# A change to a kernel

A Trainium2 kernel in Tile for eight cores. Each change is traced through the code before it is run; then its result is given, and at the end why.

## The inputs

From the reference program:

~~~python
kernel_name = 'mk_seq_postln_d1_jaxref_r4_80aa3b'
~~~

The reference program's inputs, by name, type and shape, before any split over the cores:

~~~text
L0_attn_x: bfloat16 [8, 512, 256]
L0_attn_ln1_w: bfloat16 [256]
L0_attn_ln1_b: bfloat16 [256]
L0_attn_Wqk: bfloat16 [64, 256]
L0_attn_bqk: bfloat16 [64]
L0_attn_Wv: bfloat16 [512, 256]
L0_attn_bv: bfloat16 [512]
L0_attn_Wg: bfloat16 [512, 256]
L0_attn_bg: bfloat16 [512]
L0_attn_Wo: bfloat16 [256, 512]
L0_attn_bo: bfloat16 [256]
L0_attn_ln2_w: bfloat16 [256]
L0_attn_ln2_b: bfloat16 [256]
L0_attn_gamma: bfloat16 [4, 64]
L0_attn_beta: bfloat16 [4, 64]
L0_attn_pos_emb: bfloat16 [65]
L0_ffn_Wfc_s: bfloat16 [256, 1024]
L0_ffn_bfc_s: bfloat16 [1024]
L0_ffn_Wproj_s: bfloat16 [1024, 256]
L0_ffn_bproj_s: bfloat16 [256]
L0_ffn_Wr: bfloat16 [256, 8]
L0_ffn_Wfc: bfloat16 [8, 256, 1024]
L0_ffn_bfc: bfloat16 [8, 1024]
L0_ffn_Wproj: bfloat16 [8, 1024, 256]
L0_ffn_bproj: bfloat16 [8, 256]
~~~

## The kernel

This version passes the check below.

~~~python
import contextlib
import numpy as np
import ml_dtypes
import concourse.bass as bass
from concourse import mybir
from concourse.libnrt import PhysicalAddress, get_dma_mask_from_physical, logical_to_physical_core_id
AF = mybir.ActivationFunctionType
OP = mybir.AluOpType
BF = mybir.dt.bfloat16
F32 = mybir.dt.float32
F16 = mybir.dt.float16
U32 = mybir.dt.uint32
I32 = mybir.dt.int32
E = mybir.EngineType
def _route(arm, rank):
    dst = logical_to_physical_core_id(arm.logical - arm.logical % 8 + rank, arm.node_id_4, trn_type="TRN2")
    return PhysicalAddress.from_phys(dst), get_dma_mask_from_physical(arm.pa.phys, dst)
def _arrivals(arm):
    phys = [logical_to_physical_core_id(arm.logical - arm.logical % 8 + r, arm.node_id_4, trn_type="TRN2") for r in range(8)]
    return sum(bin(get_dma_mask_from_physical(p, phys[0])).count("1") for p in phys[1:])
def input_shard_spec():
    return {"L0_attn_x": (("core_a", "core_b", "hbm"), None, None)}
def _consts():
    P = 128
    r = np.arange(P)
    ident = np.eye(P, dtype=np.float32)
    swap = np.where(r < 64, r, 64 + (r - 64 + 32) % 64)
    perm = np.zeros((P, P), np.float32)
    perm[swap, r] = 1.0
    ff = (r[:, None] % 64 == r[None, :] % 64).astype(np.float32)
    flip = np.zeros((P, P), np.float32)
    flip[r, (r // 64) * 64 + 63 - r % 64] = 1.0
    ones = np.ones((P, P), np.float32)
    ut = (r[:, None] < r[None, :]).astype(np.float32)
    half = 32
    pos = np.arange(512, dtype=np.float32)
    inv = (np.float32(10000.0) ** (-np.arange(half, dtype=np.float32) / np.float32(half))).astype(np.float32)
    sinu = pos[:, None] * inv[None, :]
    sin, cos = np.sin(sinu).T, np.cos(sinu).T
    cs = np.concatenate([cos, cos, -sin, sin], 0)
    one0 = np.zeros((P, P), np.float32)
    one0[0] = 1.0
    cen = np.eye(256, dtype=np.float32) - np.float32(1 / 256)
    cen = np.concatenate([cen[:P], cen[P:]], 1)
    a = np.concatenate([ident, perm, cen], 1).astype(ml_dtypes.bfloat16)
    b = np.concatenate([ff, flip, cs, ones, ut, one0], 1).astype(ml_dtypes.bfloat16)
    iota2 = np.broadcast_to(np.arange(512)[None], (P, 512))
    iotat = np.broadcast_to(np.arange(256)[None], (P, 256))
    aux = np.zeros((P, 4, 4))
    aux[:, :, 0] = r[:, None] + 128 * (np.arange(4) % 2)[None]
    h = np.concatenate([iota2, iotat, aux.reshape(P, 16)], 1).astype(np.float16)
    iota8 = np.broadcast_to(np.arange(8)[None], (P, 8))
    slotid = r[:, None] + 128 * (np.arange(8) % 4)[None]
    f = np.concatenate([iota8, slotid], 1).astype(np.float32)
    return a, b, h, f
def kernel(tc, ins, outs):
    nc = tc.nc
    out = outs[0]
    I = {k.replace("L0_attn_", "").replace("L0_ffn_", "f_"): v for k, v in ins.items()}
    cd = [nc.inline_tensor(v, name=f"k_consts{i}") for i, v in enumerate(_consts())]
    rdram = nc.dram_tensor("k_rel", [1, 128], BF)
    V, S, G, T = nc.vector, nc.scalar, nc.gpsimd, nc.tensor
    def row2(ap):
        return ap.rearrange("(r c) -> r c", c=128)
    with (
        tc.sbuf_pool(name="w", bufs=1) as wp,
        tc.sbuf_pool(name="sb", bufs=2) as sb,
        tc.psum_pool(name="ps", bufs=1) as ps,
        contextlib.ExitStack() as es,
    ):
        def W(shape, dt, name):
            return wp.tile(shape, dt, name=name)
        def mm(shape=(128, 512), dt=F32):
            return ps.tile(list(shape), dt, name="mm", tag="mm", bufs=4)
        def tp(shape=(128, 1024), dt=BF):
            return ps.tile(list(shape), dt, name="tp", tag="tp", bufs=2)
        def ac(shape=(128, 2, 256), dt=F32):
            return ps.tile(list(shape), dt, name="ac", tag="ac", bufs=2)
        es.enter_context(tc.manual_schedule())
        vecA = W([32, 128], BF, "vecA")
        V.memset(vecA[:], 0.0)
        lnw = W([32, 128], BF, "lnw")
        V.memset(lnw[:], 0.0)
        S.preload_act_table_set("sqrt_and_others")
        eps = W([128, 1], F32, "eps")
        V.memset(eps[:], 1e-5)
        wu = W([128, 512], BF, "wu")
        V.memset(wu[:], 0.0)
        neghalf = W([128, 4], F32, "neghalf")
        G.memset(neghalf[:], -0.5)
        brow = W([128, 512], BF, "brow")
        G.memset(brow[:], 0.0)
        q, q2, q3 = nc.sync, nc.scalar, nc.gpsimd
        x = W([128, 4, 256], BF, "x")
        ca = W([128, 768], BF, "ca")
        pe = W([1, 65], BF, "pe")
        wqk = W([128, 256], BF, "wqk")
        wv = W([128, 4, 256], BF, "wv")
        wg = W([128, 4, 256], BF, "wg")
        wo = W([128, 2, 512], BF, "wo")
        w2 = W([128, 256], BF, "w2")
        cb = W([128, 1152], BF, "cb")
        xs = I["x"][0].rearrange("(c p) d -> p c d", p=128)
        q.dma_start(out=x[:, 0:2, :], in_=xs[:, 0:2, :])
        q2.dma_start(out=x[:, 2:4, :], in_=xs[:, 2:4, :])
        q.dma_start(out=ca[:], in_=cd[0][:, :])
        q2.dma_start(out=lnw[0:2], in_=row2(I["ln1_w"]))
        q2.dma_start(out=lnw[2:4], in_=row2(I["ln1_b"]))
        q3.dma_start(out=w2[:], in_=I["ln2_w"][None, :].to_broadcast([128, 256]))
        q3.dma_start(out=pe[:], in_=I["pos_emb"][None, :])
        q.dma_start(out=wqk[:], in_=bass.AP(tensor=I["Wqk"], offset=0, ap=[[0, 2], [256, 64], [1, 256]]))
        q2.dma_start(out=vecA[0:1, 0:64], in_=I["bqk"][None, :])
        q.dma_start(out=wo[:], in_=I["Wo"].rearrange("(c p) d -> p c d", p=128))
        q.dma_start(out=vecA[1:5, 0:64], in_=I["gamma"][:, :])
        q.dma_start(out=vecA[5:9, 0:64], in_=I["beta"][:, :])
        ident, perm, cen = ca[:, 0:128], ca[:, 128:256], ca[:, 256:768].rearrange("p (k d) -> p k d", k=2)
        q.dma_start(out=wv[:], in_=I["Wv"].rearrange("(c p) d -> p c d", p=128))
        q.dma_start(out=vecA[17:19], in_=row2(I["bo"]))
        q.dma_start(out=vecA[13:17], in_=row2(I["bg"]))
        q.dma_start(out=wg[:], in_=I["Wg"].rearrange("(c p) d -> p c d", p=128))
        bvb = W([128, 512], BF, "bvb")
        q.dma_start(out=bvb[:], in_=I["bv"][None, :].to_broadcast([128, 512]))
        q.dma_start(out=cb[:], in_=cd[1][:, :])
        ff, flip, cs = cb[:, 0:128], cb[:, 128:256], cb[:, 256:768]
        ones, ut, one0 = cb[:, 768:896], cb[:, 896:1024], cb[:, 1024:1152]
        b2 = W([128, 256], BF, "b2")
        rel = W([1, 128], BF, "rel")
        vecB = W([88, 128], BF, "vecB")
        late = [lambda: q.dma_start(out=b2[:], in_=I["ln2_b"][None, :].to_broadcast([128, 256]))]
        q.dma_start(out=vecB[64:72], in_=row2(I["f_bfc_s"]))
        q.dma_start(out=vecB[0:64], in_=I["f_bfc"].rearrange("e (r c) -> (e r) c", c=128))
        q.dma_start(out=vecB[72:88], in_=I["f_bproj"].rearrange("e (r c) -> (e r) c", c=128))
        bps = W([128, 256], BF, "bps")
        q.dma_start(out=bps[:], in_=I["f_bproj_s"][None, :].to_broadcast([128, 256]))
        wr = W([128, 2, 8], BF, "wr")
        late[0]()
        q.dma_start(out=wr[:], in_=I["f_Wr"].rearrange("(c p) e -> p c e", p=128))
        ch = W([128, 784], F16, "ch")
        cf = W([128, 16], F32, "cf")
        iota, iotat, aux = ch[:, 0:512], ch[:, 512:768], ch[:, 768:784].rearrange("p (c a) -> p c a", c=4)
        iota8, slotid = cf[:, 0:8], cf[:, 8:16]
        every = [W([128, 8, 512], BF, f"every{h}") for h in range(2)]
        vg = W([128, 8, 512], BF, "vg")
        xga = W([128, 2, 2, 768], BF, "xga")
        yTa = W([128, 2, 2, 768], BF, "yTa")
        yte = [W([128, 2, 512], BF, f"yte{i}") for i in range(3)]
        def bn(c, src, st, mv):
            V.bn_stats(st[:, c, :], src)
            V.bn_aggr(mv[:, c, :], st[:, c, :])
        def rstd(mv, cs_):
            n = cs_.stop - cs_.start
            rs = sb.tile([128, n], F32, name="rs", bufs=8)
            G.tensor_scalar(rs[:], mv[:, cs_, 1], 1e-5, None, OP.add)
            G.tensor_tensor(rs[:], rs[:], neghalf[:, 0:n], OP.pow)
            return rs
        def sd(mv, cs_):
            n = cs_.stop - cs_.start
            r = sb.tile([128, n], F32, name="sd", bufs=8)
            S.activation(r[:], mv[:, cs_, 1], AF.Sqrt, bias=eps[:])
            return r
        def recip(r):
            V.reciprocal(r[:], r[:])
            return r
        def transp(dst, blocks, idn, eng):
            t = tp()
            for n, b in enumerate(blocks):
                T.transpose(t[:, 128 * n : 128 * n + 128], b, ident if idn is None else idn)
            eng(dst, t[:, : 128 * len(blocks)])
        def flat(t):
            return t[:].rearrange("p a b -> p (a b)")
        def warm(n):
            p = mm()
            for _ in range(n):
                T.matmul(p[:], wu[:, 0:128], wu[:], start=True, stop=True)
        warm(10)
        st = W([128, 4, 6], F32, "st1")
        mv = W([128, 4, 2], F32, "mv1")
        xn = W([128, 4, 256], BF, "xn")
        sds = []
        for h in range(2):
            for c in (2 * h, 2 * h + 1):
                bn(c, x[:, c, :], st, mv)
            sds.append(sd(mv, slice(2 * h, 2 * h + 2)))
        S.preload_act_table_set("silu_and_others")
        G.tensor_copy(rel[:], pe[:, 32:33].to_broadcast([1, 128]))
        G.tensor_copy(rel[:, 63:96], pe[:, 0:33])
        G.tensor_copy(rel[:, 31:63], pe[:, 32:0:-1])
        hank = W([128, 64], BF, "hank")
        wfc, wpj = [], []
        srcs = [(I["f_Wfc_s"], I["f_Wproj_s"])] + [(I["f_Wfc"][e], I["f_Wproj"][e]) for e in range(8)]
        for e in range(9):
            a = W([128, 2, 1024], BF, f"wfc{e}")
            if e == 0:
                q.dma_start(out=rdram[0:1, 0:128], in_=rel[:, 0:128])
            q.dma_start(out=a[:], in_=srcs[e][0].rearrange("(c p) h -> p c h", p=128))
            if e == 0:
                q.dma_start(out=hank[:], in_=bass.AP(tensor=rdram, offset=0, ap=[[0, 2], [1, 64], [1, 64]]))
                q.dma_start(out=cf[:], in_=cd[3][:, :])
                q.dma_start(out=ch[:], in_=cd[2][:, :])
            b = W([128, 8, 256], BF, f"wpj{e}")
            q.dma_start(out=b[:], in_=srcs[e][1].rearrange("(c p) h -> p c h", p=128))
            wfc.append(a)
            wpj.append(b)
        woT, woW = W([128, 4, 256], BF, "woT"), W([128, 4, 256], BF, "woW")
        def wot(jj):
            p = mm((128, 2, 256))
            for j in (2 * jj, 2 * jj + 1):
                for k in range(2):
                    T.matmul(p[:, j % 2, :], wo[:, k, 128 * j : 128 * j + 128], cen[:, k, :], start=k == 0, stop=k == 1)
            return p
        wqkT = W([128, 2, 128], BF, "wqkT")
        xT = W([128, 2, 512], BF, "xT")
        xtp = [ac((128, 512), BF) for k in range(2)]
        def xnorm(c):
            V.tensor_scalar(xn[:, c, :], x[:, c, :], mv[:, c, 0:1], sds[c // 2][:, c % 2 : c % 2 + 1], OP.subtract, OP.mult)
            for k in range(2):
                T.transpose(xtp[k][:, 128 * c : 128 * c + 128], xn[:, c, 128 * k : 128 * k + 128], ident)
        cL = W([128, 32], F32, "cL")
        t = tp()
        T.transpose(t[:, 0:32], lnw[:], ident[0:32, 0:32])
        tq = tp()
        for k in range(2):
            T.transpose(tq[:, 128 * k : 128 * k + 128], wqk[:, 128 * k : 128 * k + 128], perm)
        recip(sds[0])
        xnorm(0)
        xnorm(1)
        recip(sds[1])
        warm(2)
        xnorm(2)
        xnorm(3)
        V.tensor_copy(cL[:], t[:, 0:32])
        V.tensor_copy(flat(wqkT), tq[:, 0:256])
        V.tensor_scalar(xT[:, 0, :], xtp[0][:], cL[:, 0:1], cL[:, 2:3], OP.mult, OP.add)
        V.tensor_copy(vecA[0:9, 64:96], vecA[0:9, 32:64])
        V.tensor_copy(vecA[0:9, 96:128], vecA[0:9, 0:32])
        S.activation(xT[:, 1, :], xtp[1][:], AF.Identity, scale=cL[:, 1:2], bias=cL[:, 3:4])
        wop = [wot(0)]
        u_ps = ac((128, 512))
        for k in range(2):
            T.matmul(u_ps[:], wqkT[:, k, :], xT[:, k, :], start=k == 0, stop=k == 1)
        cA = W([128, 32], F32, "cA")
        t = tp()
        T.transpose(t[:, 0:32], vecA[:], ident[0:32, 0:32])
        V.tensor_copy(cA[:], t[:, 0:32])
        wvT = W([128, 2, 512], BF, "wvT")
        transp(flat(wvT), [wv[:, j, 128 * k : 128 * k + 128] for k in range(2) for j in range(4)], None, V.tensor_copy)
        u = W([128, 512], BF, "u")
        S.activation(u[:], u_ps[:], AF.Silu, bias=cA[:, 0:1])
        wgT = W([128, 2, 512], BF, "wgT")
        transp(flat(wgT), [wg[:, j, 128 * k : 128 * k + 128] for k in range(2) for j in range(4)], None, S.copy)
        bob = W([128, 2], BF, "bob")
        G.tensor_copy(bob[:], cA[:, 17:19])
        TT = {}
        def head(h, eng=V):
            tt = W([128, 512], BF, f"T{h}")
            eng.tensor_scalar(tt[:], u[:], cA[:, 1 + h : 2 + h], cA[:, 5 + h : 6 + h], OP.mult, OP.add)
            eng.tensor_tensor(tt[:], tt[:], cs, OP.mult)
            TT[h] = tt
        v = vg[:, 0:4, :]
        gT = vg[:, 4:8, :]
        def val(c):
            p = mm()
            for k in range(2):
                T.matmul(p[:], xT[:, k, 128 * c : 128 * c + 128], wvT[:, k, :], start=k == 0, stop=k == 1)
            return p
        def val2(c, p):
            vb = sb.tile([128, 512], F32, name="vb")
            V.tensor_tensor(vb[:], p[:], bvb[:], OP.add)
            S.activation(v[:, c, :], vb[:], AF.Silu)
        def gate(j):
            p = mm()
            for k in range(2):
                T.matmul(p[:], wgT[:, k, 128 * j : 128 * j + 128], xT[:, k, :], start=k == 0, stop=k == 1)
            S.activation(gT[:, j, :], p[:], AF.Silu, bias=cA[:, 13 + j : 14 + j])
        head(2)
        head(1, G)
        bias = W([128, 128], F32, "bias")
        G.memset(bias[:], -1e30)
        vp = [val(0), val(1)]
        kf = W([128, 512], BF, "kf")
        kfp = ac((128, 512))
        T.matmul(kfp[:], ff, TT[2][:], start=True, stop=True)
        S.copy(kf[:], kfp[:])
        val2(0, vp[0])
        head(3)
        S.copy(woT[:, 0:2, :], wop[0][:])
        wop.append(wot(1))
        bop = tp((128, 256), F32)
        for k in range(2):
            T.matmul(bop[0:1, :], bob[:, k : k + 1], cen[:, k, :], start=k == 0, stop=k == 1)
        S.copy(brow[0:1, 0:256], bop[0:1, :])
        G.tensor_tensor(brow[0:1, 256:512], brow[0:1, 0:256], w2[0:1, :], OP.mult)
        vp.append(val(2))
        lk = W([128, 4, 128], BF, "lk")
        aos = {}
        def ln_bias(c, pool):
            aos[c] = pool((128, 256), F32)
            T.matmul(aos[c][:], one0, brow[:, 0:256], start=True, stop=False)
        p = mm()
        for c in range(4):
            s_ = slice(128 * c, 128 * c + 128)
            T.matmul(p[:, s_], TT[3][:, s_], ff, start=True, stop=True)
        val2(1, vp[1])
        S.copy(flat(lk), p[:])
        vp.append(val(3))
        ln_bias(0, ac)
        ln_bias(1, ac)
        head(0)
        S.copy(woT[:, 2:4, :], wop[1][:])
        w2b = w2[:, None, :].to_broadcast([128, 2, 256])
        G.tensor_tensor(woW[:, 0:2, :], woT[:, 0:2, :], w2b, OP.mult)
        G.tensor_tensor(woW[:, 2:4, :], woT[:, 2:4, :], w2b, OP.mult)
        val2(2, vp[2])
        val2(3, vp[3])
        gate(0)
        bp = tp((128, 64), F32)
        T.matmul(bp[:], flip, hank[:], start=True, stop=True)
        V.tensor_copy(bias[0:64, 0:64], bp[0:64])
        V.tensor_copy(bias[64:128, 64:128], bp[64:128])
        p = mm()
        for c in range(4):
            s_ = slice(128 * c, 128 * c + 128)
            T.matmul(p[:, s_], kf[:, s_], TT[0][:, s_], start=True, stop=True)
        z = W([128, 4, 128], F32, "z")
        V.scalar_tensor_tensor(z[:], p[:].rearrange("p (a b) -> p a b", a=4), 1.0 / 64, bias[:, None, :].to_broadcast([128, 4, 128]), OP.mult, OP.add)
        at = W([128, 4, 128], BF, "at")
        V.scalar_tensor_tensor(at[:], z[:], 0.0, z[:], OP.max, OP.mult)
        gate(1)
        kvp = mm()
        for c in range(4):
            T.matmul(kvp[:], lk[:, c, :], v[:, c, :], start=c == 0, stop=c == 3)
        kv = W([128, 512], BF, "kv")
        S.mul(kv[:], kvp[:], 1.0 / 512)
        gate(2)
        gate(3)
        t = tp()
        T.transpose(t[:, 0:88], vecB[:], ident[0:88, 0:88])
        cB = W([128, 88], F32, "cB")
        S.copy(cB[:], t[:, 0:88])
        S.preload_act_table_set("sqrt_and_others")
        gd = W([128, 4, 512], BF, "gd")
        def attend(h):
            s_ = slice(256 * h, 256 * h + 256)
            for jj in range(2):
                p = mm((128, 2, 256))
                for i in range(2):
                    j = 2 * jj + i
                    T.matmul(p[:, i, :], kv[:, 128 * j : 128 * j + 128], TT[1][:, s_], start=True, stop=False)
                    for c in range(2):
                        T.matmul(p[:, i, 128 * c : 128 * c + 128], v[:, 2 * h + c, 128 * j : 128 * j + 128], at[:, 2 * h + c, :], start=False, stop=c == 1)
                V.tensor_tensor(gd[:, 2 * jj : 2 * jj + 2, s_], p[:], gT[:, 2 * jj : 2 * jj + 2, s_], OP.mult)
        xb = W([128, 4, 256], F32, "xb")
        G.tensor_tensor(xb[:], x[:], b2[:, None, :].to_broadcast([128, 4, 256]), OP.add)
        G.memset(xga[:, :, :, 512:768], 0.0)
        for t in yte:
            G.memset(t[:], 0.0)
        x2 = wv
        x2T = wvT
        y1 = W([128, 4, 256], F32, "y1")
        sq = W([128, 256], F32, "sq")
        mv2 = W([128, 4, 2], F32, "mv2")
        st3, mv3 = W([128, 4, 6], F32, "st3"), W([128, 4, 2], F32, "mv3")
        rsq, rs3, aoc = [None] * 4, [None] * 2, [None] * 4
        def outproj(c):
            for j in range(4):
                T.matmul(aos[c][:], gd[:, j, 128 * c : 128 * c + 128], woT[:, j, :], start=False, stop=j == 3)
            S.activation(sq[:], aos[c][:], AF.Square, scale=1.0 / 16, accum_out=mv2[:, c, 1:2])
            rsq[c] = sd(mv2, slice(c, c + 1))
        def weighted(c, pool):
            ao = aoc[c] = pool((128, 256), F32)
            T.matmul(ao[:], one0, brow[:, 256:512], start=True, stop=False)
            for j in range(4):
                T.matmul(ao[:], gd[:, j, 128 * c : 128 * c + 128], woW[:, j, :], start=False, stop=j == 3)
        def resid1(c):
            recip(rsq[c])
            V.scalar_tensor_tensor(y1[:, c, :], aoc[c][:], rsq[c][:], xb[:, c, :], OP.mult, OP.add)
        def aggr(h):
            for c in (2 * h, 2 * h + 1):
                V.bn_aggr(mv3[:, c, :], st3[:, c, :])
            rs3[h] = sd(mv3, slice(2 * h, 2 * h + 2))
        def norm(c):
            V.tensor_scalar(x2[:, c, :], y1[:, c, :], mv3[:, c, 0:1], rs3[c // 2][:, c % 2 : c % 2 + 1], OP.subtract, OP.mult)
        def x2t(h):
            t = tp((128, 2, 256))
            for i in range(2):
                for k in range(2):
                    T.transpose(t[:, k, 128 * i : 128 * i + 128], x2[:, 2 * h + i, 128 * k : 128 * k + 128], ident)
            return t
        def x2t_copy(h, t, eng=V.tensor_copy):
            eng(x2T[:, :, 256 * h : 256 * h + 256], t[:])
        def norm_act(h):
            recip(rs3[h])
            nb = sb.tile([128, 2], F32, name="nb")
            V.scalar_tensor_tensor(nb[:], mv3[:, 2 * h : 2 * h + 2, 0], -1.0, rs3[h][:], OP.mult, OP.mult)
            for c in (2 * h, 2 * h + 1):
                S.activation(x2[:, c, :], y1[:, c, :], AF.Identity, scale=rs3[h][:, c % 2 : c % 2 + 1], bias=nb[:, c % 2 : c % 2 + 1])
        hs = every[0]
        def logits(h):
            for c in (2 * h, 2 * h + 1):
                for k in range(2):
                    T.matmul(lg[h][:, c % 2, :], x2T[:, k, 128 * c : 128 * c + 128], wr[:, k, :], start=k == 0, stop=k == 1)
        def shared_fc(j, h):
            s_ = slice(0, 512) if h == 2 else slice(256 * h, 256 * h + 256)
            p = mm((128, s_.stop - s_.start))
            for k in range(2):
                T.matmul(p[:], wfc[0][:, k, 128 * j : 128 * j + 128], x2T[:, k, s_], start=k == 0, stop=k == 1)
            S.activation(hs[:, j, s_], p[:], AF.Gelu_apprx_tanh, bias=cB[:, 64 + j : 65 + j])
        attend(0)
        attend(1)
        for c in (0, 1):
            outproj(c)
            weighted(c, tp)
            resid1(c)
            V.bn_stats(st3[:, c, :], y1[:, c, :])
        for c in (2, 3):
            ln_bias(c, mm)
            outproj(c)
        aggr(0)
        for c in (2, 3):
            weighted(c, mm)
        warm(4)
        norm_act(0)
        resid1(2)
        resid1(3)
        V.bn_stats(st3[:, 2, :], y1[:, 2, :])
        V.bn_stats(st3[:, 3, :], y1[:, 3, :])
        aggr(1)
        S.preload_act_table_set("gelu_apprx_tanh_and_others")
        lg = [ac((128, 2, 8)) for h in range(2)]
        x2t_copy(0, x2t(0))
        warm(2)
        recip(rs3[1])
        norm(2)
        norm(3)
        logits(0)
        shared_fc(0, 0)
        shared_fc(1, 0)
        x2b = x
        G.tensor_tensor(x2b[:], x2[:], bps[:, None, :].to_broadcast([128, 4, 256]), OP.add)
        mx = W([128, 4, 8], F32, "mx")
        mi = W([128, 4, 8], U32, "mi")
        def top(h):
            for c in (2 * h, 2 * h + 1):
                V.max(mx[:, c, :], lg[h][:, c % 2, :])
            for c in (2 * h, 2 * h + 1):
                V.max_index(mi[:, c, :], mx[:, c, :], lg[h][:, c % 2, :])
        xt1 = x2t(1)
        shared_fc(2, 0)
        shared_fc(3, 0)
        top(0)
        x2t_copy(1, xt1)
        logits(1)
        top(1)
        for j in range(4, 6):
            shared_fc(j, 2)
        ef = W([128, 4, 2], F32, "ef")
        V.tensor_copy(ef[:], mi[:, :, 0:2])
        i8 = iota8[:, None, None, :].to_broadcast([128, 4, 2, 8])
        eb = ef[:, :, :, None].to_broadcast([128, 4, 2, 8])
        mk = W([128, 2, 4, 2, 8], BF, "mk")
        V.tensor_tensor(mk[:, 0], i8, eb, OP.is_equal)
        V.tensor_tensor(mk[:, 1], i8, eb, OP.is_gt)
        sel = W([128, 2, 4, 8], BF, "sel")
        mkf = mk[:].rearrange("p t c i e -> p (t c) i e")
        V.tensor_tensor(sel[:].rearrange("p t c e -> p (t c) e"), mkf[:, :, 0, :], mkf[:, :, 1, :], OP.add)
        d = W([128, 4], F32, "d")
        V.tensor_tensor(d[:], mx[:, :, 0], mx[:, :, 1], OP.subtract)
        th = W([128, 4], F32, "th")
        S.activation(th[:], d[:], AF.Tanh, scale=0.5)
        rk = tp((128, 8, 8), F32)
        for c in range(4):
            o = 4 * (c // 2)
            T.matmul(rk[:, o : o + 3, :], ones, sel[:, 1, c, None, :].to_broadcast([128, 3, 8]), start=c == 0, stop=False, skip_group_check=True)
        for c in range(4):
            o, i = 4 * (c // 2), c % 2
            T.matmul(rk[:, o + 1 + i, :], ut, sel[:, 0, c, :], start=False, stop=False, skip_group_check=True)
            n = 2 - i
            T.matmul(rk[:, o + 2 + i : o + 4, :], ones, sel[:, 0, c, None, :].to_broadcast([128, n, 8]), start=False, stop=c == 3, skip_group_check=True)
        rk4 = rk[:].rearrange("p (h a) e -> p h a e", h=2)
        tmp = W([128, 4, 2, 8], F32, "tmp")
        for h in range(2):
            V.tensor_tensor(tmp[:, 2 * h : 2 * h + 2], mk[:, 0, 2 * h : 2 * h + 2], rk4[:, h, 1:3, None, :].to_broadcast([128, 2, 2, 8]), OP.mult)
        sl = W([128, 4, 2], F32, "sl")
        V.tensor_reduce(sl[:], tmp[:], axis=mybir.AxisListType.X, op=OP.add)
        G.tensor_copy(aux[:, :, 1], sl[:, :, 0])
        G.tensor_copy(aux[:, :, 2], th[:])
        G.tensor_scalar(aux[:, :, 3], th[:], -0.5, 0.5, OP.mult, OP.add)
        Pm = every[1][:].rearrange("p (c a) f -> p c (a f)", a=2).bitcast(F16)
        pa = [sb.tile([128, 512], F16, name="pa", bufs=4) for c in range(4)]
        for j in range(6, 8):
            shared_fc(j, 2)
        for j in range(4):
            shared_fc(j, 1)
        cnt = W([1, 34], I32, "cnt")
        tot = W([1, 8], F32, "tot")
        def regs(a, b, engines, lo, hi, why):
            _, vv = nc.values_load_multi_w_load_instructions(cnt[0:1, a:b], engines=engines, min_val=lo, max_val=hi, skip_runtime_bounds_check_because=why)
            return list(vv)
        pairs = "counts of at most 512 tokens, clamped to at least 1 on the device"
        first = "counts of at most 256 tokens"
        start = "sums of the counts of at most 512 pairs"
        rest = "the last expert has at most 256 of a half's 512 pairs, so its slots start at 256 or later"
        eng_of = {E.PE: T, E.Activation: S, E.DVE: V}
        def shapes(engine):
            eng = eng_of[engine]
            vals = regs(0, 4, (engine,), 1, 512, pairs) + regs(4, 8, (engine,), 1, 512, pairs)
            for e in range(8):
                eng.move_shape([eng.shape_register(e)], [[(1, vals[e])]])
        def onehot(c, i):
            V.tensor_scalar((Pm[:, c, 0:512] if i else pa[c][:]), iota, sl[:, c, i : i + 1], None, OP.is_equal)
        onehot(0, 0)
        onehot(0, 1)
        V.tensor_copy(tot[:], rk[0:1, 3, :])
        V.tensor_copy(cnt[:, 8:16], rk[0:1, 3, :])
        V.tensor_tensor(tot[:], tot[:], rk[0:1, 7, :], OP.add)
        V.tensor_copy(cnt[:, 16:24], rk[0:1, 0, :])
        V.tensor_copy(cnt[:, 24:32], rk[0:1, 4, :])
        V.tensor_scalar(cnt[:, 0:8], tot[:], 1.0, None, OP.max)
        V.tensor_scalar(cnt[:, 32:34], rk4[0:1, :, 0, 7], -256.0, None, OP.add)
        shapes(E.Activation)
        for c in range(4):
            if c < 3:
                onehot(c + 1, 0)
            V.tensor_tensor(Pm[:, c, 0:512], Pm[:, c, 0:512], pa[c][:], OP.add)
            if c < 3:
                onehot(c + 1, 1)
        acc = [ac() for h in range(2)]
        for h in range(2):
            T.matmul(acc[h][:], ident, x2b[:, h::2, :], start=True, stop=False, skip_group_check=True)
        def shared_proj(c):
            for j in range(8):
                yield T.matmul(acc[c % 2][:, c // 2, :], hs[:, j, 128 * c : 128 * c + 128], wpj[0][:, j, :], start=False, stop=False, skip_group_check=True)
        filler = (m for c in range(4) for m in shared_proj(c))
        for _ in range(8):
            next(filler)
        gp = [[mm() for k in range(2)] for h in range(2)]
        for h in range(2):
            for c in (2 * h, 2 * h + 1):
                for k in range(2):
                    T.matmul(gp[h][k][:], x2[:, c, 128 * k : 128 * k + 128], Pm[:, c, 0:512], start=c % 2 == 0, stop=c % 2 == 1)
        for _ in range(8):
            next(filler)
        shapes(E.PE)
        dve = (E.DVE,)
        n0s = regs(8, 12, dve, 0, 256, first)
        off = [regs(16, 20, dve, 0, 512, start), regs(24, 28, dve, 0, 512, start)]
        for k in range(2):
            S.copy(xga[:, k, 0, 0:512], gp[0][k][:])
        for k in range(2):
            (S.copy if k else V.tensor_copy)(xga[:, k, 1, 0:512], gp[1][k][:])
        tc.no_sync_barrier()
        ax_ps = tp((128, 8, 4), F32)
        for b in range(8):
            for c in (2 * (b // 4), 2 * (b // 4) + 1):
                T.matmul(ax_ps[:, b, :], Pm[:, c, 128 * (b % 4) : 128 * (b % 4) + 128], aux[:, c, :], start=c % 2 == 0, stop=c % 2 == 1)
        ax = W([128, 8, 4], F32, "ax")
        xge, hTs, pp = [None] * 8, [None] * 8, [None] * 8
        def part(buf, e, h):
            return (buf[:, :, h, 256:768] if e == 7 else buf[:, :, h, :])[:, :, bass.ds(off[h][e], 256)]
        def fetch(e):
            t = xge[e] = sb.tile([128, 2, 512], BF, name="xge", bufs=3)
            V.tensor_copy(t[:, :, 0:256], part(xga, e, 0))
            V.tensor_copy(t[:, :, bass.ds(n0s[e], 256)], part(xga, e, 1))
        def fc(e, j):
            pr, ar = T.shape_register(e), S.shape_register(e)
            if j == 0:
                hTs[e] = sb.tile([128, 8, 512], BF, name="hT")
            p = mm()
            for k in range(2):
                T.matmul(p[:].shape_from_register(pr), wfc[1 + e][:, k, 128 * j : 128 * j + 128], xge[e][:, k, 0:512].shape_from_register(pr), start=k == 0, stop=k == 1)
            S.activation(hTs[e][:, j, :].shape_from_register(ar), p[:].shape_from_register(ar), AF.Gelu_apprx_tanh, bias=cB[:, 8 * e + j : 8 * e + j + 1])
        def proj(e, j, ks=(0, 1)):
            pr = T.shape_register(e)
            if pp[e] is None:
                pp[e] = [(mm if e == 7 else tp)((128, 512), F32) for k in range(2)]
            for k in ks:
                T.matmul(pp[e][k][:].shape_from_register(pr), wpj[1 + e][:, j, 128 * k : 128 * k + 128], hTs[e][:, j, :].shape_from_register(pr), start=j == 0, stop=j == 7)
        def collect(e):
            dr, ar = V.shape_register(e), S.shape_register(e)
            dst = yte[e % 3]
            for k in range(2):
                b = cB[:, 72 + 2 * e + k : 73 + 2 * e + k]
                if e == 7 and k:
                    S.activation(dst[:, k, 0:512].shape_from_register(ar), pp[e][k][:].shape_from_register(ar), AF.Identity, bias=b)
                else:
                    V.tensor_scalar(dst[:, k, 0:512].shape_from_register(dr), pp[e][k][:].shape_from_register(dr), b, None, OP.add)
            V.tensor_copy(part(yTa, e, 0), dst[:, :, 0:256])
            V.tensor_copy(part(yTa, e, 1), dst[:, :, bass.ds(n0s[e], 256)])
        fetch(0)
        V.tensor_copy(ax[:], ax_ps[:])
        gt = W([128, 8], F32, "gt")
        V.tensor_tensor(gt[:], ax[:, :, 1], slotid, OP.is_equal)
        V.tensor_tensor(gt[:], gt[:], ax[:, :, 2], OP.mult)
        V.tensor_tensor(gt[:], gt[:], ax[:, :, 3], OP.add)
        Gm = vg
        fetch(1)
        fetch(2)
        shapes(E.DVE)
        n0s += regs(12, 16, dve, 0, 256, first)
        off[0] += regs(20, 23, dve, 0, 512, start)
        off[1] += regs(28, 31, dve, 0, 512, start)
        last_off = regs(32, 34, dve, 0, 256, rest)
        off[0].append(last_off[0])
        off[1].append(last_off[1])
        for j in range(8):
            fc(0, j)
            for _ in range(2):
                next(filler, None)
        def expert(e):
            for j in range(12):
                if e < 7 and j < 8:
                    fc(e + 1, j)
                if j > 3:
                    proj(e, j - 4)
                if e == 0:
                    next(filler, None)
            G.tensor_scalar(Gm[:, e, 0:256], iotat, ax[:, e, 0:1], gt[:, e : e + 1], OP.is_equal, OP.mult)
            if e == 6:
                S.preload_act_table_set("sqrt_and_others")
            collect(e)
            if e + 3 < 8:
                fetch(e + 3)
        y = gd[:].rearrange("p a (b d) -> p (a b) d", d=256)
        def back(b, eng):
            t = mm((128, 512), BF) if b % 2 else tp((128, 512), BF)
            for i in range(2):
                for k in range(2):
                    s_ = 256 * (b % 2) + 128 * i
                    T.transpose(t[:, 256 * i + 128 * k : 256 * i + 128 * k + 128], yTa[:, k, b // 2, s_ : s_ + 128], ident)
            eng(y[:, 2 * b : 2 * b + 2, :].rearrange("p a b -> p (a b)"), t[:])
        def combine_mm(c):
            h, i = c // 2, c % 2
            for b in range(4 * h, 4 * h + 4):
                T.matmul(acc[i][:, h, :], Gm[:, b, 128 * i : 128 * i + 128], y[:, b, :], start=False, stop=b % 4 == 3, skip_group_check=True)
        def last():
            for k in range(2):
                for j in range(8):
                    proj(7, j, (k,))
            G.tensor_scalar(Gm[:, 7, 0:256], iotat, ax[:, 7, 0:1], gt[:, 7:8], OP.is_equal, OP.mult)
            collect(7)
            back(0, S.copy)
            back(2, S.copy)
            back(1, V.tensor_copy)
        expert(0)
        cc = es.enter_context(tc.collective(replica_groups=[list(range(8))], shared_outs=[t[:] for t in every], sems=4))
        for e in range(1, 7):
            expert(e)
        last()
        mine = [W([128, 256], BF, f"mine{c}") for c in range(4)]
        yf = y1
        st4, mv4 = W([128, 4, 6], F32, "st4"), W([128, 4, 2], F32, "mv4")
        rs4 = [None] * 4
        def combine(c):
            a = acc[c % 2][:, c // 2, :]
            combine_mm(c)
            bn(c, a, st4, mv4)
            rs4[c] = sd(mv4, slice(c, c + 1))
            S.copy(yf[:, c, :], a)
        def send(c):
            recip(rs4[c])
            V.tensor_scalar(mine[c][:], yf[:, c, :], mv4[:, c, 0:1], rs4[c][:], OP.subtract, OP.mult)
            rows = out[:, 128 * c : 128 * c + 128, :].rearrange("r p d -> p r d")
            dst = every[c // 2][:, :, 256 * (c % 2) : 256 * (c % 2) + 256]
            for arm in tc.SwitchCoreId([E.Pool, E.SP]):
                rank = arm.logical % 8
                if rank:
                    pa, mask = _route(arm, 0)
                    cc.remote_dma(dst[:, rank, :], mine[c][:], remote_sem=cc.sems[c], pid=pa.pnc, routing_id=pa.rid, dma_engine_mask=mask)
                else:
                    if c == 0:
                        cc.wait_entry_barrier(synchronizes=[t[:] for t in every])
                    nc.sync.dma_start(out=rows[:, 0], in_=mine[c][:])
                    cc.wait_inc(cc.sems[c], _arrivals(arm), acquire=[dst])
                    nc.sync.dma_start(out=rows[:, 1:8], in_=dst[:, 1:8, :])
        combine(0)
        back(3, S.copy)
        send(0)
        for c in range(1, 4):
            combine(c)
            send(c)
~~~

## The check

Each version is built for the chip and then run in the instruction-level simulator with its race detector on. The run must end, and the outputs must be finite and agree with the reference within bounds. A version can fail by a data race, a semaphore race, a deadlock, NaN or inf, wrong values, a read of memory that it has not written, or a refusal by the build. The simulator fills memory that was never written with NaN and refuses most reads of bytes that still belong to an earlier tile. Tile gives a tile its slot at its first write; tiles of one tag take their slots in the order in which the code first writes them, while other ready work may be reordered; a deadlock over slots is found when the kernel is built.

## Change 1, to the kernel above

~~~diff
--- before.py
+++ after.py
@@ -371,13 +371,14 @@
             T.matmul(ao[:], one0, brow[:, 256:512], start=True, stop=False)
             for j in range(4):
                 T.matmul(ao[:], gd[:, j, 128 * c : 128 * c + 128], woW[:, j, :], start=False, stop=j == 3)
-        def resid1(c):
-            recip(rsq[c])
+        def resid1(c, ready=False):
+            if not ready:
+                recip(rsq[c])
             V.scalar_tensor_tensor(y1[:, c, :], aoc[c][:], rsq[c][:], xb[:, c, :], OP.mult, OP.add)
-        def aggr(h):
+        def aggr(h, on_pool=False):
             for c in (2 * h, 2 * h + 1):
                 V.bn_aggr(mv3[:, c, :], st3[:, c, :])
-            rs3[h] = sd(mv3, slice(2 * h, 2 * h + 2))
+            rs3[h] = (rstd if on_pool else sd)(mv3, slice(2 * h, 2 * h + 2))
         def norm(c):
             V.tensor_scalar(x2[:, c, :], y1[:, c, :], mv3[:, c, 0:1], rs3[c // 2][:, c % 2 : c % 2 + 1], OP.subtract, OP.mult)
         def x2t(h):
@@ -419,17 +420,17 @@
         for c in (2, 3):
             weighted(c, mm)
         warm(4)
+        resid1(2)
+        recip(rsq[3])
         norm_act(0)
-        resid1(2)
-        resid1(3)
+        resid1(3, True)
         V.bn_stats(st3[:, 2, :], y1[:, 2, :])
         V.bn_stats(st3[:, 3, :], y1[:, 3, :])
-        aggr(1)
+        aggr(1, True)
         S.preload_act_table_set("gelu_apprx_tanh_and_others")
         lg = [ac((128, 2, 8)) for h in range(2)]
         x2t_copy(0, x2t(0))
         warm(2)
-        recip(rs3[1])
         norm(2)
         norm(3)
         logits(0)
@@ -548,6 +549,7 @@
             S.copy(xga[:, k, 0, 0:512], gp[0][k][:])
         for k in range(2):
             (S.copy if k else V.tensor_copy)(xga[:, k, 1, 0:512], gp[1][k][:])
+        act_off = regs(32, 33, (E.Activation,), 0, 256, rest)[0]
         tc.no_sync_barrier()
         ax_ps = tp((128, 8, 4), F32)
         for b in range(8):
@@ -572,20 +574,23 @@
         def proj(e, j, ks=(0, 1)):
             pr = T.shape_register(e)
             if pp[e] is None:
-                pp[e] = [(mm if e == 7 else tp)((128, 512), F32) for k in range(2)]
+                pp[e] = [tp((128, 512), F32) for k in range(2)]
             for k in ks:
-                T.matmul(pp[e][k][:].shape_from_register(pr), wpj[1 + e][:, j, 128 * k : 128 * k + 128], hTs[e][:, j, :].shape_from_register(pr), start=j == 0, stop=j == 7)
+                T.matmul(pp[e][k][:].shape_from_register(pr), wpj[1 + e][:, j, 128 * k : 128 * k + 128], hTs[e][:, j, :].shape_from_register(pr), start=j == 0 and e < 7, stop=j == 7, skip_group_check=e == 7)
         def collect(e):
-            dr, ar = V.shape_register(e), S.shape_register(e)
+            dr = V.shape_register(e)
             dst = yte[e % 3]
             for k in range(2):
                 b = cB[:, 72 + 2 * e + k : 73 + 2 * e + k]
-                if e == 7 and k:
-                    S.activation(dst[:, k, 0:512].shape_from_register(ar), pp[e][k][:].shape_from_register(ar), AF.Identity, bias=b)
-                else:
-                    V.tensor_scalar(dst[:, k, 0:512].shape_from_register(dr), pp[e][k][:].shape_from_register(dr), b, None, OP.add)
+                V.tensor_scalar(dst[:, k, 0:512].shape_from_register(dr), pp[e][k][:].shape_from_register(dr), b, None, OP.add)
             V.tensor_copy(part(yTa, e, 0), dst[:, :, 0:256])
             V.tensor_copy(part(yTa, e, 1), dst[:, :, bass.ds(n0s[e], 256)])
+        def collect_last():
+            b = [cB[:, 86 + k : 87 + k] for k in range(2)]
+            V.tensor_scalar(part(yTa, 7, 0)[:, 0], pp[7][0][:, 0:256], b[0], None, OP.add)
+            S.activation(yTa[:, 1, 0, 256:768][:, bass.ds(act_off, 256)], pp[7][1][:, 0:256], AF.Identity, bias=b[1])
+            for k in range(2):
+                V.tensor_scalar(part(yTa, 7, 1)[:, k], pp[7][k][:, bass.ds(n0s[7], 256)], b[k], None, OP.add)
         fetch(0)
         V.tensor_copy(ax[:], ax_ps[:])
         gt = W([128, 8], F32, "gt")
@@ -610,6 +615,10 @@
             for j in range(12):
                 if e < 7 and j < 8:
                     fc(e + 1, j)
+                if e == 6 and j == 5:
+                    pp[7] = [mm() for k in range(2)]
+                    for p in pp[7]:
+                        V.memset(p[:], 0.0)
                 if j > 3:
                     proj(e, j - 4)
                 if e == 0:
@@ -628,37 +637,37 @@
                     s_ = 256 * (b % 2) + 128 * i
                     T.transpose(t[:, 256 * i + 128 * k : 256 * i + 128 * k + 128], yTa[:, k, b // 2, s_ : s_ + 128], ident)
             eng(y[:, 2 * b : 2 * b + 2, :].rearrange("p a b -> p (a b)"), t[:])
-        def combine_mm(c):
+        def combine_mm(c, bs=range(4)):
             h, i = c // 2, c % 2
-            for b in range(4 * h, 4 * h + 4):
-                T.matmul(acc[i][:, h, :], Gm[:, b, 128 * i : 128 * i + 128], y[:, b, :], start=False, stop=b % 4 == 3, skip_group_check=True)
+            for b in bs:
+                T.matmul(acc[i][:, h, :], Gm[:, 4 * h + b, 128 * i : 128 * i + 128], y[:, 4 * h + b, :], start=False, stop=b == 3, skip_group_check=True)
         def last():
             for k in range(2):
                 for j in range(8):
                     proj(7, j, (k,))
             G.tensor_scalar(Gm[:, 7, 0:256], iotat, ax[:, 7, 0:1], gt[:, 7:8], OP.is_equal, OP.mult)
-            collect(7)
+            collect_last()
             back(0, S.copy)
+            t = [mm((128, 256), BF) for i in range(2)]
+            for i in range(2):
+                for k in range(2):
+                    T.transpose(t[i][:, 128 * k : 128 * k + 128], yTa[:, k, 0, 256 + 128 * i : 384 + 128 * i], ident)
+                (S.copy if i else V.tensor_copy)(y[:, 2 + i, :], t[i][:])
             back(2, S.copy)
-            back(1, V.tensor_copy)
         expert(0)
         cc = es.enter_context(tc.collective(replica_groups=[list(range(8))], shared_outs=[t[:] for t in every], sems=4))
         for e in range(1, 7):
             expert(e)
         last()
         mine = [W([128, 256], BF, f"mine{c}") for c in range(4)]
-        yf = y1
         st4, mv4 = W([128, 4, 6], F32, "st4"), W([128, 4, 2], F32, "mv4")
         rs4 = [None] * 4
-        def combine(c):
-            a = acc[c % 2][:, c // 2, :]
-            combine_mm(c)
-            bn(c, a, st4, mv4)
+        def stat(c):
+            bn(c, acc[c % 2][:, c // 2, :], st4, mv4)
             rs4[c] = sd(mv4, slice(c, c + 1))
-            S.copy(yf[:, c, :], a)
         def send(c):
             recip(rs4[c])
-            V.tensor_scalar(mine[c][:], yf[:, c, :], mv4[:, c, 0:1], rs4[c][:], OP.subtract, OP.mult)
+            V.tensor_scalar(mine[c][:], acc[c % 2][:, c // 2, :], mv4[:, c, 0:1], rs4[c][:], OP.subtract, OP.mult)
             rows = out[:, 128 * c : 128 * c + 128, :].rearrange("r p d -> p r d")
             dst = every[c // 2][:, :, 256 * (c % 2) : 256 * (c % 2) + 256]
             for arm in tc.SwitchCoreId([E.Pool, E.SP]):
@@ -672,9 +681,16 @@
                     nc.sync.dma_start(out=rows[:, 0], in_=mine[c][:])
                     cc.wait_inc(cc.sems[c], _arrivals(arm), acquire=[dst])
                     nc.sync.dma_start(out=rows[:, 1:8], in_=dst[:, 1:8, :])
-        combine(0)
+        for c in range(2):
+            combine_mm(c)
+        stat(0)
         back(3, S.copy)
+        stat(1)
         send(0)
-        for c in range(1, 4):
-            combine(c)
-            send(c)
+        combine_mm(2)
+        stat(2)
+        send(1)
+        combine_mm(3)
+        stat(3)
+        send(2)
+        send(3)
~~~

### Trace

1. The diff, hunk by hunk.
   - `resid1(c, ready)` and `aggr(h, on_pool)`: an optional reciprocal, and a Pool path through `rstd` (tag `rs`, 8 bufs).
   - Tail of attention: `resid1(2)` and `recip(rsq[3])` move ahead of `norm_act(0)`. `aggr(1, True)` is used, and `recip(rs3[1])` is dropped.
   - `act_off`: one ACT register from `cnt[0:1, 32:33]`.
   - `proj`/`collect`/`collect_last`: expert 7 accumulates without `start`, and its result goes straight into `yTa`.
   - `expert(6)` at j == 5: two `mm` tiles, zeroed by VectorE.
   - `combine_mm`, `last`: `back(1)` becomes two `mm` bf16 tiles.
   - `stat`/`send`: `yf` goes away, and normalisation reads `acc` in PSUM; the order of the tail changes.

2. Reciprocals. `rsq[2]` is inverted inside `resid1(2)`, `rsq[3]` by the explicit `recip(rsq[3])`, and `resid1(3, True)` skips it, so each is inverted once. `rsq[0]` and `rsq[1]` keep the default. `rs3[0]` comes from `sd` and `norm_act(0)` inverts it. `rs3[1]` comes from `rstd`, which computes (var + 1e-5)^-0.5, already the inverse. `norm(2)` and `norm(3)` multiply by it, and the removed `recip(rs3[1])` would have undone it. The values agree.

3. Is `rstd` legal and fed? It reads `mv3[:, 2:4, 1]` (SBUF, written by `V.bn_aggr`) and `neghalf[:, 0:2]`, set by `G.memset(neghalf[:], -0.5)` on all 128 partitions. All operands are fp32 SBUF, so Pool never touches PSUM. The second Pool instruction reads the same partitions as the first wrote, and Tile adds the waits. The Trainium skill does not say whether Pool has `pow`; the helper is printed but was not called in the passing version. That leaves a small build risk, with no line against it. The new tag costs 8 small slots.

4. Could the moved `resid1(2)` block the DVE queue? It needs `aoc[2]` (two slots for `weighted`, two for `ln_bias`: all four `mm`), `rsq[2]` from ACT, and `xb` from Pool. All precede it in code, and none needs `norm_act(0)`. `warm(4)` waits for an `mm` slot released by the Square and Sqrt inputs of `aos[2]`, which are ACT reads issued earlier. There is no cycle.

5. `act_off`. `cnt[:, 32:34]` is written by `V.tensor_scalar(cnt[:, 32:34], rk4[0:1, :, 0, 7], -256.0, ...)` before `shapes(E.Activation)`, long before the new load. Column 32 is half 0, the same value as `last_off[0]`. The destination `yTa[:, 1, 0, 256:768]` is 512 wide, and 256 + 256 = 512 at most, so it is inside.

6. `mm` slots in `expert(6)`. The tag has four slots. First-write order is fc(7,0)…fc(7,5), pp0, pp1, fc(7,6), fc(7,7), t0, t1, then `back(3)`. Counting round: fc4 = 0, fc5 = 1, pp0 = 2, pp1 = 3, fc6 = 0, fc7 = 1. The memsets need slots 2 and 3 freed by the Gelu reads of fc(7,2) and fc(7,3). On DVE they stand after `collect(5)` and before `collect(6)`, so nothing they wait for is behind them. fc6 needs the Gelu of fc4, which is earlier on ACT. t0 and t1 take slots after `fc` or after `collect_last`, both earlier in code. `if pp[e] is None` is false for e = 7, so `last` does not allocate again. No deadlock appears.

7. Accumulating without `start`. Every one of the 16 matmuls of expert 7 has `start=False`. Stale written-bits could be set (columns that fc(7,2) wrote) or clear. The Trainium skill's PSUM page states that a VectorE memset to 0.0 with no first_mm gives the same answer either way on trn2: add onto zero, or overwrite at the first touch and then add. The first touch at j = 0 sets the bits, and j = 1…7 add. The memset is fp32, so the 4-byte PSUM write rule holds. Groups: pp0 and pp1 are separate banks, and `skip_group_check` is set for e == 7.

8. `collect_last` reads `pp[7][k][:, 0:256]` whole, although the shape register covers only the count n. Columns past n were zeroed by the memset, so they are finite and never unwritten. `bass.ds(n0s[7], 256)` with n0 ≤ 256 ends at 512 at most, inside the bank. Bias: `cB[:, 86 + k]` equals 72 + 2·7 + k, and the last index is 87 of 88.

9. Placement in `yTa`. `part(yTa, 7, 0)[:, 0]` is [128, 256] at 256 + off. The real tokens of expert 7 end at column 512, since each half has exactly 512 pairs; the surplus lands in 512..767, which no transpose reads. Half 1 uses columns from n0, as the old copy did. Suspicion: the ACT write could run ahead of `collect(6)`, whose DVE copies overlap it with surplus. Both name the tile `yTa`, with static extents 0:768 and 256:768, so Tile orders the write after write. DVE and ACT both read pp1's bank; the same-bank tracker serializes them. The Identity runs with the sqrt set preloaded after all the Gelus of fc(7); Identity is a filler function, and the compiler would place a load otherwise.

10. `last`: the old `back(1)` covered columns 256..511 of half 0 into `y[:, 2:4]`. New: i = 0 gives 256:384 into `y[:, 2]`, i = 1 gives 384:512 into `y[:, 3]`. Each t is bf16 [128, 256], filled fully by k = 0, 1, in its own bank.

11. `combine_mm(c)`: c = 0 gives h = 0, i = 0, blocks 0..3; c = 3 gives h = 1, i = 1, blocks 4..7, stop at b == 3. The indices equal the old ones. Blocks 6 and 7 come from `back(3, S.copy)`, before `combine_mm(2)`. The accumulators keep `start=False` on banks started by the `ident` matmuls, and the 32 filler matmuls are drained: 8 + 8 + 16.

12. Does `combine_mm(2)` collide with readers? It writes `acc[0][:, 1, :]` while `send(0)` reads `acc[0][:, 0, :]` of the same bank. `send(0)` is written first, and Tile serializes same-bank accesses of two engines. `combine_mm(3)` against `send(1)` on `acc[1]` is the same shape. No `start` clears the sibling half. `tensor_scalar` has one PSUM tensor input and fp32 SBUF scalars: legal.

13. Sends keep the order 0, 1, 2, 3 with `cc.sems[c]` one per send; waits and the entry barrier are unchanged. Rank 0's SP waits only on remote arrivals, which never depend on rank 0's later compute beyond the unchanged entry barrier. `recip(rs4[c])` follows `stat(c)` in every case. The tag `sd` now has 11 tiles over 8 slots, all released by earlier reads.

14. Weighing: no fault was found. The riskiest access is expert 7's full-width read of a partly computed PSUM bank, closed by `V.memset(p[:], 0.0)`. What remains is Pool `pow` and the dynamic ACT destination at build time. The forecast is a pass.

Verdict before the run: it passes the check (chance of passing: 80 in 100).

### Result

The version passed the check.

## Why change 1 passed

A near version read memory that it had not written, or went out of bounds:

~~~text
concourse.bass_interp.WorkerFailure: Worker process crashed during simulation: 1 (exit code 1), 2 (exit code 1), 3 (exit code 1), 4 (exit code 1), 5 (exit code 1), 6 (exit code 1), 7 (exit code 1), 8 (exit code 1)
Worker 1 raised RuntimeError: Attempt to read data for psum tensor mm_1407 (id: 144) accessed memory that's potentially conflicting with
- mm_748 (line 74, id: 61)
- mm_1075 (line 74, id: 88)
~~~

From that version to this one:

~~~diff
--- before.py
+++ after.py
@@ -575,7 +575,7 @@
             pr = T.shape_register(e)
             if pp[e] is None:
-                pp[e] = [(mm if e == 7 else tp)((128, 512), F32) for k in range(2)]
+                pp[e] = [tp((128, 512), F32) for k in range(2)]
             for k in ks:
-                T.matmul(pp[e][k][:].shape_from_register(pr), wpj[1 + e][:, j, 128 * k : 128 * k + 128], hTs[e][:, j, :].shape_from_register(pr), start=j == 0, stop=j == 7)
+                T.matmul(pp[e][k][:].shape_from_register(pr), wpj[1 + e][:, j, 128 * k : 128 * k + 128], hTs[e][:, j, :].shape_from_register(pr), start=j == 0 and e < 7, stop=j == 7, skip_group_check=e == 7)
         def collect(e):
             dr = V.shape_register(e)
@@ -616,4 +616,8 @@
                 if e < 7 and j < 8:
                     fc(e + 1, j)
+                if e == 6 and j == 5:
+                    pp[7] = [mm() for k in range(2)]
+                    for p in pp[7]:
+                        V.memset(p[:], 0.0)
                 if j > 3:
                     proj(e, j - 4)
~~~

The riskiest place is `collect_last`. It reads expert 7's PSUM result at fixed width, `pp[7][0][:, 0:256]` and `pp[7][k][:, bass.ds(n0s[7], 256)]`, while `proj` writes only as many columns as the count in `pr`. Columns past that count still belong to the earlier `mm` tiles that last wrote them.

`V.memset(p[:], 0.0)` over both `mm()` tiles makes all 512 columns the new tile's own and finite. The real tokens of a half end at column 512 of `yTa`; the surplus lands above it, where no transpose reads.

The near version allocates `pp[7]` from `mm` but has no memset. Its message says that a read of `mm_1407` touched bytes of `mm_748` and `mm_1075`; `mm_1407` must be one tile of `pp[7]`, read past the columns its matmuls wrote: every other `mm` tile is read only where it was written, and the memset that removes the fault covers only these two. This is the rule in the stated check: most reads of bytes that still belong to an earlier tile are refused, and this one was.

The memset goes with `start=j == 0 and e < 7`. The PSUM skill page says that on trn2 a VectorE memset to 0.0 with no first_mm is right whether the written-bits are set or clear, so the sums are unaffected.

The trace in hindsight. The forecast was right, and step 8 decided it, with step 7 for the sums.

Step 4 is false at "the Square and Sqrt inputs of `aos[2]`": only the Square reads `aos[c]`; the Sqrt in `sd` reads `mv2`.

Step 13 is false at "Rank 0's SP waits only on remote arrivals": its first store also waits for the local `mine[c]`, and `cc.wait_inc` itself executes nothing, so of the two stores only the later one, of `dst[:, 1:8, :]`, waits for the arrivals.

Neither changes the verdict. Recounted: 16 matmuls for expert 7, 32 fillers, 11 `sd` tiles. The result settles for the checker step 3's guess that Pool takes `OP.pow`, and step 14's doubt over the dynamic ACT destination.

To carry over. When a read of a PSUM tile written at a register-held width becomes a fixed-width read, check that something writes every column first. A zero memset does so on trn2, and matmuls without `start` then give the right sums whether the written-bits are set or clear.
